# A change to a kernel

A Trainium2 kernel in raw Bass. Each change is traced through the code before it is run; then its result is given, and at the end why.

## The inputs

The reference program's inputs, by name, type and shape:

~~~text
x: float32 [8, 512, 256]
ctx_1024: float32 [8, 512, 256]
L0_attn_Wq: float32 [256, 256]
L0_attn_bq: float32 [256]
L0_attn_Wk: float32 [256, 256]
L0_attn_bk: float32 [256]
L0_attn_Wv: float32 [256, 256]
L0_attn_bv: float32 [256]
L0_attn_Wp: float32 [256, 256]
L0_attn_bp: float32 [256]
L0_xattn_W_Q: float32 [16, 256, 64]
L0_xattn_W_K: float32 [16, 256, 64]
L0_xattn_W_V: float32 [16, 256, 64]
L0_xattn_W_O: float32 [16, 64, 256]
L0_xattn_b_Q: float32 [16, 64]
L0_xattn_b_K: float32 [16, 64]
L0_xattn_b_V: float32 [16, 64]
L0_xattn_b_O: float32 [256]
L0_ffn_Wg: float32 [8, 256]
L0_ffn_W1: float32 [8, 512, 256]
L0_ffn_b1: float32 [8, 512]
L0_ffn_W2: float32 [8, 512, 256]
L0_ffn_b2: float32 [8, 512]
L0_ffn_W3: float32 [8, 256, 512]
L0_ffn_b3: float32 [8, 256]
~~~

## The kernel

This version passes the check below. Parts that the changes do not touch are left out, as marked.

~~~python
from contextlib import ExitStack
import numpy as np
import concourse.bass as bass
from concourse import mybir
F32 = mybir.dt.float32
BF16 = mybir.dt.bfloat16
FP8 = mybir.dt.float8e4
U32 = mybir.dt.uint32
I32 = mybir.dt.int32
ALU = mybir.AluOpType
ACT = mybir.ActivationFunctionType
AX_X = mybir.AxisListType.X
P = 128
NB, SEQ, DIM = 8, 512, 256
TOK = NB * SEQ
TT = SEQ // P
DC = DIM // P
LIN_D = 16
HEADS, HD = 16, 64
PAIRS = HEADS // 2
INNER = HEADS * HD
STEPS = PAIRS * TT
NE, FF, TOPK = 8, 512, 2
FC = FF // P
ROWTILES = TOK // P
MOE_TILES = TOK * TOPK // P + NE - 1
LIST_COLS = MOE_TILES + 2
DUMP = TOK * TOPK
EPS = 1e-5
FAR = 1e30
C_IDENT, C_CAUSAL, C_TRI, C_BLOCK, C_IOTA, C_LANE = 0, P, 2 * P, 3 * P, 4 * P, 5 * P
C_COLS = 5 * P + 8
# ... lines 33 to 43 left out
    t[:, C_LANE + 3] = 2 * np.arange(P) + 2
    t[:, C_LANE + 4] = -0.5
    t[:, C_LANE + 5] = -0.5
    t[:, C_LANE + 6] = -0.5
    t[:, C_LANE + 7] = -0.5
    return t
def at(i, per, k):
    return i * per + k
def decoder_kernel(nc, x, xT, cT, Wq, Wk, Wv, Wp, bq, bk, bv, bp, WQ, WK, WV, WO, bQ, bK, bV, bO,
                   WgT, W1T, b1, W2T, b2, W3T, b3, consts, out):
    x2_d = nc.dram_tensor("x2_rows", (TOK, DIM), F32, kind="Internal").ap()
    y_d = nc.dram_tensor("expert_rows", (DUMP + P, DIM), F32, kind="Internal").ap()
    with ExitStack() as ctx:
        def sb(name, shape, dt=F32):
            return ctx.enter_context(nc.sbuf_tensor(name, shape, dt))
        def sem(name):
            return ctx.enter_context(nc.semaphore(name))
        PS = ctx.enter_context(nc.psum_tensor("PS", [P, 8, 512], F32))
        cst = sb("cst", [P, C_COLS])
        ident = cst[:, C_IDENT:C_IDENT + P]
        ident_b = sb("ident_b", [P, P], BF16)
        causal_b = sb("causal_b", [P, P], BF16)
# ... lines 66 to 69 left out
        w1_sb = sb("w1_sb", [P, NE * DC * FF])
        ARENA = 40 * 1024
        arena = sb("arena", [P, ARENA])
        used = [0, 0]
        def view(stage, *shape, dt=F32):
            n = int(np.prod(shape)) * (4 if dt in (F32, U32, I32) else 2 if dt == BF16 else 1) // 4
            a = used[stage]
            used[stage] += n
            assert used[stage] <= ARENA, used
            v = arena[:, a:a + n]
            if dt != F32:
                v = v.bitcast(dt)
            if len(shape) > 1:
                names = "abc"[:len(shape)]
                v = v.rearrange(f"p ({' '.join(names)}) -> p {' '.join(names)}",
                                **dict(zip(names[1:], shape[1:])))
            return v
# ... lines 87 to 102 left out
        x1q_s = view(0, TT, DIM, dt=FP8)
        x1qT_s = view(0, DC, SEQ, dt=BF16)
        stats, mv, rstd = view(0, TT, 8), view(0, TT, 2), view(0, TT)
        QT, KT = view(0, 2, SEQ), view(0, 2, SEQ)
        V_s = view(0, 2, TT, P)
        ZT = view(0, PAIRS, SEQ)
        prob, pnorm = view(0, 2, 2, SEQ), view(0, 2, 2, SEQ)
        smin, ssum, sinv = view(0, 2, 2), view(0, 2, 2), view(0, 2, 2)
        PT = [view(0, TT, SEQ) for _ in range(4)]
        used[0] -= 4 * TT * SEQ
        kv_s = view(0, TT, 2 * DIM)
        ek_s, rk_s = view(0, TT, DIM), view(0, TT, DIM)
        eq_s, rq_s = view(0, DC, SEQ), view(0, DC, SEQ)
        qe_s, qm_s = view(0, DC, SEQ), view(0, DC, SEQ)
        x2T_s = rk_s.rearrange("p a b -> p (a b)").rearrange("p (a b) -> p a b", a=DC)
        stage_w = [prob.rearrange("p a b c -> p (a b c)"), pnorm.rearrange("p a b c -> p (a b c)")]
        w2_sb = view(1, NE * DC * FF)
        w3_sb = view(1, NE * FC * DIM)
        b1_b, b2_b, b3_b = view(1, NE * FF), view(1, NE * FF), view(1, NE * DIM)
        mark = used[1]
        top = view(1, ROWTILES, NE)
        topi = view(1, ROWTILES, NE, dt=U32)
# ... lines 125 to 128 left out
        before = view(1, ROWTILES, NE)
# ... lines 130 to 146 left out
        xgT = sb("xgT", [P, 2, DIM])
# ... lines 148 to 161 left out
        p_xt, p_proj, p_s, p_t, p_z = sem("x1qT_mm"), sem("proj_mm"), sem("score_mm"), sem("probT_mm"), sem("z_mm")
        p_y2, p_x2t, p_lg = sem("attn_out_mm"), sem("x2T_mm"), sem("logit_mm")
        a_q, a_k, a_m, a_xt, a_kq = sem("q_exp_relu"), sem("k_exp_relu"), sem("kTvW_sb"), sem("x1qT_sb"), sem("KQ_sb")
        a_e, a_t, a_x2t = sem("exp_done"), sem("probT0_sb"), sem("x2T_sb")
# ... lines 166 to 168 left out
        d_min, d_inv, d_t, d_v, d_z, d_x2, d_lg = sem("row_min"), sem("row_inv"), sem("probT1_sb"), sem("V_sb"), sem("Z_sb"), sem("x2_rows_sb"), sem("logits_sb")
        g_ca, g_cq, g_res, g_ve, g_rs, g_n, g_res2 = sem("ctx_added"), sem("ctx_rounded"), sem("x_plus_bias"), sem("var_eps"), sem("rstd"), sem("prob_normed"), sem("x1_plus_bias")
# ... lines 171 to 174 left out
        m_xt, m_xs, m_g, m_v, m_ht, m_o = sem("xgT_mm"), sem("xgT_sb"), sem("g_mm"), sem("v_mm"), sem("hT_mm"), sem("o_mm")
        m_gb, m_vb, m_si_, m_h, m_hs, m_yo = sem("g_bias"), sem("v_bias"), sem("silu"), sem("h_sb"), sem("hT_sb"), sem("yo_sb")
        c_mix, c_pre, c_st, c_mv, c_ve, c_rs, c_o = sem("mix_half"), sem("mix_pre"), sem("mix_stats"), sem("mix_mv"), sem("mix_ve"), sem("mix_rstd"), sem("mix_out")
        s_passed = sem("waits_passed")
        def wait_alone(eng, semaphore, value):
            eng.wait_ge(semaphore, value)
            eng.sem_inc(s_passed, 1)
        def tile(u, k):
            return u * 2 + k, u + k // 2, k % 2
        block = ctx.enter_context(nc.Block())
        ds = bass.ds
        N_WRAW = 12
        raw_w = [(w, wt, k, n) for w, wt in ((WQ, wQ), (WK, wK), (WV, wV)) for k in range(DC) for n in range(2)]
        @block.sync
        def _(sp):
            sp.dma_start(cst[:, :], consts).then_inc(s_const, 16)
            def load_batch(i):
                sp.dma_start(xT_s, xT[:, ds(i * SEQ, SEQ)].rearrange("(c p) t -> p c t", p=P)).then_inc(s_xT, 16)
                sp.dma_start(cT_s, cT[:, ds(i * SEQ, SEQ)].rearrange("(c p) t -> p c t", p=P)).then_inc(s_cT, 16)
                sp.dma_start(xr_s, x[ds(i * SEQ, SEQ), :].rearrange("(a p) d -> p a d", p=P)).then_inc(s_xr, 16)
            for w, dst in ((Wq, wq), (Wk, wk), (Wv, wv), (Wp, wp)):
                sp.dma_start(dst, w.rearrange("(c p) n -> p c n", p=P)).then_inc(s_wlin, 16)
            sp.dma_start(bq_c, bq.rearrange("(c p) -> p c", p=P), allow_slow_non_contiguous=True).then_inc(s_wlin, 16)
            sp.dma_start(bkv_b[:, 0:DIM], bk.partition_broadcast(P)).then_inc(s_wlin, 16)
            sp.dma_start(bkv_b[:, DIM:2 * DIM], bv.partition_broadcast(P)).then_inc(s_wlin, 16)
# ... lines 200 to 214 left out
            def store_x2(i):
                sp.wait_ge(d_x2, at(i, TT, TT))
                sp.dma_start(x2_d[ds(i * SEQ, SEQ), :].rearrange("(a p) d -> p a d", p=P), x2_s).then_inc(s_x2out, 16)
# ... lines 218 to 234 left out
            sp.dma_start(b3_b, b3.partition_broadcast(P)).then_inc(s_w23, 16)
            sp.wait_ge(m_out[0], 16 * ((MOE_TILES + 1) // 2))
            sp.wait_ge(m_out[1], 16 * (MOE_TILES // 2))
            def load_mix(i, h):
                sp.dma_start(yy[:, h], y_d[ds(i * SEQ * TOPK, SEQ * TOPK), :]
                             .rearrange("(a p j) d -> p a (j d)", p=P, j=TOPK)).then_inc(c_in[h], 16)
                sp.dma_start(xx[:, h], x2_d[ds(i * SEQ, SEQ), :].rearrange("(a p) d -> p a d", p=P)).then_inc(c_in[h], 16)
            load_mix(0, 0)
            load_mix(1, 1)
            for i in range(NB):
                sp.wait_ge(c_o, TT * (i + 1))
                sp.dma_start(out[i * SEQ:(i + 1) * SEQ, :].rearrange("(a p) d -> p a d", p=P), oo[:, i % 2]).then_inc(s_out[i % 2], 16)
                if i + 2 < NB:
                    load_mix(i + 2, i % 2)
# ... lines 249 to 251 left out
        def _(pe):
            mm = nc.tensor.matmul
            def linear_attention(i):
# ... lines 255 to 287 left out
                last.then_inc(p_xt, 1)
            def proj_k(i, p):
                if p == 0:
                    pe.wait_ge(g_cq, at(i, 1, 1))
                else:
                    pe.wait_ge(d_v, at(i, PAIRS, p))
                for k in range(DC):
                    last = mm(PS[:, 7, :], wK[:, k, p * P:(p + 1) * P], cq_s[:, k, :], start=k == 0, stop=k == DC - 1)
                last.then_inc(p_proj, 1)
            def proj_q(i, p):
                pe.wait_ge(a_kq, at(i, 2 * PAIRS, 2 * p + 1))
                if p == 0:
                    pe.wait_ge(a_xt, at(i, 1, 1))
                for k in range(DC):
                    last = mm(PS[:, 7, :], wQ[:, k, p * P:(p + 1) * P], x1qT_s[:, k, :], start=k == 0, stop=k == DC - 1)
                last.then_inc(p_proj, 1)
            def proj_v(i, p):
                pe.wait_ge(a_kq, at(i, 2 * PAIRS, 2 * p + 2))
                for t in range(TT):
                    for k in range(DC):
                        last = mm(PS[:, 7, t * P:(t + 1) * P], cq_s[:, k, t * P:(t + 1) * P], wV[:, k, p * P:(p + 1) * P],
                                  start=k == 0, stop=k == DC - 1)
                last.then_inc(p_proj, 1)
            def scores(i, s):
                p, t = divmod(s, TT)
                n = (t + 1) * P
                if t == 0:
                    pe.wait_ge(a_kq, at(i, 2 * PAIRS, 2 * p + 2))
                if s >= 2:
                    pe.wait_ge(a_e, at(i, 2 * STEPS, 2 * (s - 1)))
                for e in range(2):
                    bank = 2 * (s % 2) + e
                    mm(PS[:, bank, 0:n], QT[e * HD:(e + 1) * HD, p % 2, t * P:(t + 1) * P], KT[e * HD:(e + 1) * HD, p % 2, 0:n],
                       start=True, stop=False)
                    last = mm(PS[:, bank, n - P:n], ident_b[:, :], causal_b[:, :], start=False, stop=True)
                last.then_inc(p_s, 1)
            def transposes(i, s):
                p, t = divmod(s, TT)
                pe.wait_ge(g_n, at(i, STEPS, s + 1))
                if s >= 1:
                    pe.wait_ge(a_t, at(i, STEPS, s))
                    pe.wait_ge(d_t, at(i, STEPS, s))
                for e in range(2):
                    for j in range(t + 1):
                        last = nc.tensor.transpose(PS[:, 4 + e, j * P:(j + 1) * P], pnorm[:, s % 2, e, j * P:(j + 1) * P], ident)
                last.then_inc(p_t, 1)
            def weighted(i, p):
                pe.wait_ge(a_t, at(i, STEPS, TT * (p + 1)))
                pe.wait_ge(d_t, at(i, STEPS, TT * (p + 1)))
                pe.wait_ge(d_v, at(i, PAIRS, p + 1))
                if p >= 1:
                    pe.wait_ge(d_z, at(i, PAIRS, p))
                for j in range(TT):
                    for e in range(2):
                        last = mm(PS[e * HD:(e + 1) * HD, 6, j * P:SEQ], V_s[:, p % 2, j, e * HD:(e + 1) * HD],
                                  PT[2 * (p % 2) + e][:, j, j * P:SEQ], start=j == 0, stop=j == TT - 1)
                last.then_inc(p_z, 1)
            def attention(i):
                proj_k(i, 0)
                proj_q(i, 0)
                proj_v(i, 0)
                scores(i, 0)
                scores(i, 1)
                for s in range(STEPS):
                    p, t = divmod(s, TT)
                    if s + 2 < STEPS:
                        scores(i, s + 2)
                    transposes(i, s)
                    if p + 1 < PAIRS and t < 3:
                        (proj_k, proj_q, proj_v)[t](i, p + 1)
                    if t == 0 and p >= 1:
                        weighted(i, p - 1)
                weighted(i, PAIRS - 1)
            def attention_output(i):
                pe.wait_ge(d_z, at(i, PAIRS, PAIRS))
                for t in range(TT):
                    for p in range(PAIRS):
                        last = mm(PS[:, t // 2, (t % 2) * DIM:(t % 2 + 1) * DIM], ZT[:, p, t * P:(t + 1) * P], wO[:, p, :],
                                  start=p == 0, stop=p == PAIRS - 1)
                    last.then_inc(p_y2, 1)
                pe.wait_ge(d_x2, at(i, TT, TT))
                for k in range(DC):
                    for t in range(TT):
                        last = nc.tensor.transpose(PS[:, 2 + k, t * P:(t + 1) * P], x2_s[:, t, k * P:(k + 1) * P], ident)
                last.then_inc(p_x2t, 1)
                pe.wait_ge(a_x2t, at(i, 1, 1))
                for t in range(TT):
                    for k in range(DC):
                        last = mm(PS[:, 4, t * NE:(t + 1) * NE], x2T_s[:, k, t * P:(t + 1) * P], wg[:, k, :],
                                  start=k == 0, stop=k == DC - 1)
                last.then_inc(p_lg, 1)
                pe.wait_ge(d_lg, at(i, 1, 1))
# ... lines 380 to 389 left out
            mm(PS[:, 0, 0:ROWTILES * NE], tri_b[:, :], both_b, start=True, stop=True)
            mm(PS[:, 1, 0:ROWTILES * NE], ones_b[:, :], both_b, start=True, stop=True).then_inc(r_pre, 1)
            for n in range(ROWTILES * TOPK):
                pe.wait_ge(r_hot, n + 2)
                mm(PS[:, 2, 0:2 * LIST_COLS], lane_hot[:, n % 2, :], code_hot[:, n % 2, :],
                   start=n == 0, stop=n == ROWTILES * TOPK - 1).then_inc(r_list, 1)
            def expert_of(s):
                return pe.value_load(expert[0:1, ds(s, 1)], min_val=0, max_val=NE - 1)
            def tokensT(s, nth, h):
                pe.wait_ge(m_in[h], at(nth, 16, 16))
                for k in range(DC):
                    last = nc.tensor.transpose(PS[:, 0, k * P:(k + 1) * P], xg[:, h, k * P:(k + 1) * P], ident)
                last.then_inc(m_xt, 1)
            def up(s, nth, h):
                e = expert_of(s)
                pe.wait_ge(m_xs, at(s, 1, 1))
                for bank, w, done in ((1 + h, w1_sb, m_g), (3 + h, w2_sb, m_v)):
                    for k in range(DC):
                        last = mm(PS[:, bank, :], xgT[:, h, k * P:(k + 1) * P], w[:, ds(e * (DC * FF) + k * FF, FF)],
                                  start=k == 0, stop=k == DC - 1)
                    last.then_inc(done, 1)
            def down(s, nth, h):
                e = expert_of(s)
                pe.wait_ge(m_h, at(s, 1, 1))
                for f in range(FC):
                    last = nc.tensor.transpose(PS[:, 5, f * P:(f + 1) * P], h_s[:, h, f * P:(f + 1) * P], ident)
                last.then_inc(m_ht, 1)
                pe.wait_ge(m_hs, at(s, 1, 1))
                for f in range(FC):
                    last = mm(PS[:, 6, 0:DIM], hT_s[:, f * P:(f + 1) * P], w3_sb[:, ds(e * (FC * DIM) + f * DIM, DIM)],
                              start=f == 0, stop=f == FC - 1)
                last.then_inc(m_o, 1)
            pe.wait_ge(r_tab, 1)
            pe.wait_ge(s_w1, 16)
            pe.wait_ge(s_w23, 16 * 5)
            tokensT(*tile(0, 0))
            up(*tile(0, 0))
            tokensT(*tile(0, 1))
            with pe.Fori(0, (MOE_TILES - 1) // 2) as u:
                for k in (1, 2):
                    up(*tile(u, k))
                    down(*tile(u, k - 1))
                    tokensT(*tile(u, k + 1))
            pe.wait_ge(m_yo, MOE_TILES - 1)
            down(*tile(0, MOE_TILES - 1))
        @block.scalar
        def _(act):
            A = nc.scalar.activation
            def linear_attention(i):
                for m in range(DC):
                    act.wait_ge(p_q, at(i, DC, m + 1))
                    A(eq_s[:, m, :], PS[:, m, :], ACT.Exp, bias=bq_c[:, m:m + 1])
                    A(rq_s[:, m, :], PS[:, m, :], ACT.Relu, bias=bq_c[:, m:m + 1]).then_inc(a_q, 1)
                for t in range(TT):
                    act.wait_ge(d_kv, at(i, TT, t + 1))
                    A(ek_s[:, t, :], kv_s[:, t, 0:DIM], ACT.Exp)
                    A(rk_s[:, t, :], kv_s[:, t, 0:DIM], ACT.Relu).then_inc(a_k, 1)
                act.wait_ge(p_m, at(i, 1, 1))
                A(m_s.rearrange("p a b -> p (a b)"), PS[:, 7, :], ACT.Copy).then_inc(a_m, 1)
            def proj(i, p, which):
                act.wait_ge(p_proj, at(i, 3 * PAIRS, 3 * p + which + 1))
                if which == 0:
                    A(KT[:, p % 2, :], PS[:, 7, :], ACT.Identity, bias=bK_c[:, p:p + 1]).then_inc(a_kq, 1)
                else:
                    A(QT[:, p % 2, :], PS[:, 7, :], ACT.Identity, bias=nbQ[:, p:p + 1], scale=-1.0 / HD ** 0.5).then_inc(a_kq, 1)
            def exps(i, s):
                n = (s % TT + 1) * P
                act.wait_ge(d_min, at(i, STEPS, s + 1))
                for e in range(2):
                    A(prob[:, s % 2, e, 0:n], PS[:, 2 * (s % 2) + e, 0:n], ACT.Exp, bias=smin[:, s % 2, e:e + 1], scale=-1.0,
                      accum_out=ssum[:, s % 2, e:e + 1]).then_inc(a_e, 1)
            def attention(i):
                proj(i, 0, 0)
                act.wait_ge(p_xt, at(i, 1, 1))
                A(x1qT_s, PS[:, 2:4, :], ACT.Copy).then_inc(a_xt, 1)
                proj(i, 0, 1)
                exps(i, 0)
                exps(i, 1)
                for s in range(STEPS):
                    p, t = divmod(s, TT)
                    act.wait_ge(p_t, at(i, STEPS, s + 1))
                    A(PT[2 * (p % 2)][:, 0:t + 1, t * P:(t + 1) * P],
                      PS[:, 4, 0:(t + 1) * P].rearrange("p (a b) -> p a b", b=P), ACT.Copy).then_inc(a_t, 1)
                    if s + 2 < STEPS:
                        exps(i, s + 2)
                    if p + 1 < PAIRS and t < 2:
                        proj(i, p + 1, t)
                act.wait_ge(p_x2t, at(i, 1, 1))
                A(x2T_s, PS[:, 2:4, :], ACT.Copy).then_inc(a_x2t, 1)
            act.wait_ge(s_wlin, 16 * 8)
            act.wait_ge(s_wo, 16 * 6)
            A(nbQ, bQ_c, ACT.Copy, scale=-1.0 / HD ** 0.5).then_inc(s_cb, 1)
            act.wait_ge(s_cb, 4)
            with act.Fori(0, NB) as i:
                linear_attention(i)
                attention(i)
            act.wait_ge(r_d, 3)
            A(gates[:, 1, :], choice[:, 0, :], ACT.Exp).then_inc(r_e, 1)
            def silu(s, nth, h):
                act.wait_ge(m_gb, at(s, 1, 1))
                A(silu_s[:, h, :], g_s[:, h, :], ACT.Silu).then_inc(m_si_, 1)
            def hidden(s, nth, h):
                act.wait_ge(m_ht, at(s, 1, 1))
                A(hT_s, PS[:, 5, :], ACT.Copy).then_inc(m_hs, 1)
            silu(*tile(0, 0))
            with act.Fori(0, (MOE_TILES - 1) // 2) as u:
                for k in (1, 2):
                    silu(*tile(u, k))
                    hidden(*tile(u, k - 1))
            hidden(*tile(0, MOE_TILES - 1))
        @block.vector
        def _(ve):
            V = nc.vector
            def layer_stats(n0, pre, st, mvt, done_pre, done_st, done_mv):
                for t in range(TT):
                    ve.wait_ge(done_pre, n0 + t + 1)
                    V.bn_stats(st[:, t, 0:6], pre[:, t, :]).then_inc(done_st, 1)
                for t in range(TT):
                    wait_alone(ve, done_st, n0 + t + 1)
                    V.bn_aggr(mvt[:, t, :], st[:, t, 0:6]).then_inc(done_mv, 1)
            def linear_attention(i):
# ... lines 511 to 513 left out
                for t in range(TT):
                    ve.wait_ge(a_k, at(i, TT, t + 1))
                    V.scalar_tensor_tensor(k_s[:, t, :], ek_s[:, t, :], 1.0, rk_s[:, t, :], ALU.min, ALU.add).then_inc(d_kf, 1)
                ve.wait_ge(a_q, at(i, DC, DC))
                V.scalar_tensor_tensor(q_s, eq_s, 1.0, rq_s, ALU.min, ALU.add).then_inc(d_qf, 1)
                ve.wait_ge(p_bd, at(i, 1, 1))
                V.tensor_tensor(bd_s, PS[:, 6, 0:DIM].rearrange("p (a b) -> p a b", b=P),
                                cst[:, C_BLOCK:C_BLOCK + P].unsqueeze(1).to_broadcast([P, DC, P]), ALU.mult).then_inc(d_bd, 1)
                ve.wait_ge(s_cT, at(i, 16, 16))
                V.tensor_scalar(qe_s.bitcast(U32), cT_s.bitcast(U32), 0x7F800000, None, ALU.bitwise_and).then_inc(d_ce, 1)
                ve.wait_ge(d_ce, at(i, 1, 1))
                V.tensor_scalar(qm_s, qe_s, 2.0 ** -6, 1.5 * 2.0 ** 20, ALU.max, ALU.mult).then_inc(d_cm, 1)
                ve.wait_ge(g_res, at(i, 1, 1))
                for t in range(TT):
# ... lines 528 to 532 left out
                for t in range(TT):
                    V.tensor_scalar(x1q_s[:, t, :], pre_s[:, t, :], mv[:, t, 0:1], rstd[:, t:t + 1], ALU.subtract, ALU.mult,
                                    saturate=False).then_inc(d_xq, 1)
                for t in range(TT):
                    V.tensor_scalar(x1_s[:, t, :], pre_s[:, t, :], mv[:, t, 0:1], rstd[:, t:t + 1], ALU.subtract, ALU.mult)\
                     .then_inc(d_x1, 1)
            def proj_v(i, p):
                ve.wait_ge(p_proj, at(i, 3 * PAIRS, 3 * p + 3))
                V.tensor_tensor(V_s[:, p % 2], PS[:, 7, :].rearrange("p (a b) -> p a b", b=P),
                                bV_b[:, p * P:(p + 1) * P].unsqueeze(1).to_broadcast([P, TT, P]), ALU.add).then_inc(d_v, 1)
            def row_min(i, s):
                n = (s % TT + 1) * P
                ve.wait_ge(p_s, at(i, STEPS, s + 1))
                V.tensor_reduce(smin[:, s % 2, :], PS[:, 2 * (s % 2):2 * (s % 2) + 2, 0:n], AX_X, ALU.min).then_inc(d_min, 1)
            def row_inv(i, s):
                ve.wait_ge(a_e, at(i, 2 * STEPS, 2 * s + 2))
                V.reciprocal(sinv[:, s % 2, :], ssum[:, s % 2, :]).then_inc(d_inv, 1)
            def z_rows(i, p):
                ve.wait_ge(p_z, at(i, PAIRS, p + 1))
                V.tensor_copy(ZT[:, p, :], PS[:, 6, :]).then_inc(d_z, 1)
            def attention(i):
                proj_v(i, 0)
                row_min(i, 0)
                row_min(i, 1)
                row_inv(i, 0)
                for s in range(STEPS):
                    p, t = divmod(s, TT)
                    if s + 1 < STEPS:
                        row_inv(i, s + 1)
                    if s + 2 < STEPS:
                        row_min(i, s + 2)
                    ve.wait_ge(p_t, at(i, STEPS, s + 1))
                    V.tensor_copy(PT[2 * (p % 2) + 1][:, 0:t + 1, t * P:(t + 1) * P],
                                  PS[:, 5, 0:(t + 1) * P].rearrange("p (a b) -> p a b", b=P)).then_inc(d_t, 1)
                    if p + 1 < PAIRS and t == 2:
                        proj_v(i, p + 1)
                    if t == 0 and p >= 1:
                        z_rows(i, p - 1)
                z_rows(i, PAIRS - 1)
            def attention_output(i):
                ve.wait_ge(g_res2, at(i, 1, 1))
                for t in range(TT):
                    ve.wait_ge(p_y2, at(i, TT, t // 2 * 2 + 2))
                    V.tensor_tensor(x1_s[:, t, :], PS[:, t // 2, (t % 2) * DIM:(t % 2 + 1) * DIM], res_s[:, t, :],
                                    ALU.add).then_inc(d_pre, 1)
                layer_stats(at(i, 2 * TT, TT), x1_s, stats, mv, d_pre, d_st, d_mv)
                ve.wait_ge(g_rs, at(i, 2, 2))
                wait_alone(ve, s_x2out, at(i, 16, 16))
                for t in range(TT):
                    V.tensor_scalar(x2_s[:, t, :], x1_s[:, t, :], mv[:, t, 0:1], rstd[:, t:t + 1], ALU.subtract, ALU.mult)\
                     .then_inc(d_x2, 1)
                ve.wait_ge(p_lg, at(i, 1, 1))
                V.tensor_copy(logits[:, ds(i * TT, TT), :], PS[:, 4, 0:TT * NE].rearrange("p (a b) -> p a b", b=NE))\
                 .then_inc(d_lg, 1)
            ve.wait_ge(s_const, 16)
            V.tensor_copy(ident_b[:, :], ident)
            V.tensor_copy(causal_b[:, :], cst[:, C_CAUSAL:C_CAUSAL + P]).then_inc(s_cb, 1)
            V.memset(ones_b[:, :], 1.0).then_inc(s_cb, 1)
            V.tensor_copy(tri_b[:, :], cst[:, C_TRI:C_TRI + P]).then_inc(s_cb, 1)
# ... lines 592 to 614 left out
            def done(ins):
                ins.then_inc(r_d, 1)
                step[0] += 1
                ve.wait_ge(r_d, step[0])
# ... lines 619 to 678 left out
            for n in range(ROWTILES * TOPK):
# ... lines 680 to 686 left out
                V.tensor_scalar(code_hot[:, n % 2, LIST_COLS:], cst[:, C_IOTA:C_IOTA + LIST_COLS], tile_f[:, col:col + 1],
                                float(t), ALU.is_equal, ALU.mult).then_inc(r_hot, 1)
            ve.wait_ge(r_list, ROWTILES * TOPK)
            done(V.tensor_copy(hi_s, PS[:, 2, LIST_COLS:2 * LIST_COLS]))
# ... lines 691 to 698 left out
            V.tensor_copy(hi_s, expert_f).then_inc(r_tab, 1)
            def expert_of(s):
                return ve.value_load(expert[0:1, ds(s, 1)], min_val=0, max_val=NE - 1)
            def tokensT(s, nth, h):
                ve.wait_ge(m_xt, at(s, 1, 1))
                V.tensor_copy(xgT[:, h, :], PS[:, 0, 0:DIM]).then_inc(m_xs, 1)
            def gated(s, nth, h):
                e = expert_of(s)
                ve.wait_ge(m_g, at(s, 1, 1))
                V.tensor_tensor(g_s[:, h, :], PS[:, 1 + h, :], b1_b[:, ds(e * FF, FF)], ALU.add).then_inc(m_gb, 1)
                ve.wait_ge(m_v, at(s, 1, 1))
                V.tensor_tensor(v_s[:, h, :], PS[:, 3 + h, :], b2_b[:, ds(e * FF, FF)], ALU.add).then_inc(m_vb, 1)
                ve.wait_ge(m_si_, at(s, 1, 1))
                ve.wait_ge(m_vb, at(s, 1, 1))
                V.tensor_tensor(h_s[:, h, :], silu_s[:, h, :], v_s[:, h, :], ALU.mult).then_inc(m_h, 1)
            def rows_out(s, nth, h, wait=True):
                e = expert_of(s)
                ve.wait_ge(m_o, at(s, 1, 1))
                if wait:
                    ve.wait_ge(m_out[h], nth * 16)
                V.tensor_tensor(yo[:, h, :], PS[:, 6, 0:DIM], b3_b[:, ds(e * DIM, DIM)], ALU.add).then_inc(m_yo, 1)
            ve.wait_ge(s_w23, 16 * 5)
            tokensT(*tile(0, 0))
            gated(*tile(0, 0))
            tokensT(*tile(0, 1))
            for k in (1, 2):
                gated(*tile(0, k))
                rows_out(*tile(0, k - 1), wait=False)
                tokensT(*tile(0, k + 1))
            with ve.Fori(1, (MOE_TILES - 1) // 2) as u:
                for k in (1, 2):
                    gated(*tile(u, k))
                    rows_out(*tile(u, k - 1))
                    tokensT(*tile(u, k + 1))
            rows_out(*tile(0, MOE_TILES - 1))
            for i in range(NB):
                h = i % 2
                ve.wait_ge(c_in[h], 32 * (i // 2 + 1))
                for t in range(TT):
                    V.scalar_tensor_tensor(zz[:, h, t, :], yy[:, h, t, 0:DIM], gates[:, 0, i * TT + t:i * TT + t + 1], xx[:, h, t, :],
                                           ALU.mult, ALU.add).then_inc(c_mix, 1)
                for t in range(TT):
                    ve.wait_ge(c_mix, i * TT + t + 1)
                    V.scalar_tensor_tensor(xx[:, h, t, :], yy[:, h, t, DIM:2 * DIM], gates[:, 1, i * TT + t:i * TT + t + 1],
                                           zz[:, h, t, :], ALU.mult, ALU.add).then_inc(c_pre, 1)
                layer_stats(i * TT, xx[:, h], stats4, mv4, c_pre, c_st, c_mv)
                ve.wait_ge(c_rs, i + 1)
# ... lines 746 to 751 left out
        def _(po):
            G = nc.gpsimd
            half = cst[:, C_LANE + 4:C_LANE + 8]
            def rsqrt(out_, mvt, ve_sem, n, done):
                G.tensor_scalar(out_, mvt[:, :, 1], EPS, 1.0, ALU.add, ALU.mult).then_inc(ve_sem, 1)
                wait_alone(po, ve_sem, n)
                G.tensor_tensor(out_, out_, half, ALU.pow).then_inc(done, 1)
            po.wait_ge(s_const, 16)
            po.wait_ge(s_wlin, 16 * 8)
            po.wait_ge(s_wo, 16 * 6)
            with po.Fori(0, NB) as i:
                po.wait_ge(s_xr, at(i, 16, 16))
                G.tensor_tensor(res_s, xr_s, bp_b.unsqueeze(1).to_broadcast([P, TT, DIM]), ALU.add).then_inc(g_res, 1)
                po.wait_ge(d_cm, at(i, 1, 1))
                G.tensor_tensor(qe_s, cT_s, qm_s, ALU.add).then_inc(g_ca, 1)
                po.wait_ge(g_ca, at(i, 1, 1))
                G.tensor_tensor(cq_s, qe_s, qm_s, ALU.subtract).then_inc(g_cq, 1)
                wait_alone(po, d_mv, at(i, 2 * TT, TT))
                rsqrt(rstd, mv, g_ve, at(i, 2, 1), g_rs)
                for s in range(STEPS):
                    n = (s % TT + 1) * P
                    wait_alone(po, d_inv, at(i, STEPS, s + 1))
                    for e in range(2):
                        last = G.tensor_scalar(pnorm[:, s % 2, e, 0:n], prob[:, s % 2, e, 0:n], sinv[:, s % 2, e:e + 1], 1.0,
                                               ALU.mult, ALU.mult)
                    last.then_inc(g_n, 1)
                    if s == 1:
                        po.wait_ge(d_x1, at(i, TT, TT))
                        G.tensor_tensor(res_s, x1_s, bO_b.unsqueeze(1).to_broadcast([P, TT, DIM]), ALU.add).then_inc(g_res2, 1)
                wait_alone(po, d_mv, at(i, 2 * TT, 2 * TT))
                rsqrt(rstd, mv, g_ve, at(i, 2, 2), g_rs)
            def gather(s, nth, h):
                G.tensor_copy(g_idx[:, h:h + 1], gather_l[:, ds(s, 1)]).then_inc(m_gi, 1)
                wait_alone(po, m_gi, at(s, 1, 1))
                G.indirect_dma_start(out=xg[:, h, :], out_offset=None, in_=x2_d,
                                     in_offset=bass.IndirectOffsetOnAxis(ap=g_idx[:, h:h + 1], axis=0)).then_inc(m_in[h], 16)
            def scatter(s, nth, h, first=False, second=False):
                if not (first or second):
                    po.wait_ge(m_out[h], nth * 16)
                G.tensor_copy(s_idx[:, h:h + 1], scatter_l[:, ds(s, 1)]).then_inc(m_si, 1)
                po.wait_ge(m_si, at(s, 1, 1))
                if not first:
                    po.wait_ge(m_out[1 - h], (nth + h) * 16)
                wait_alone(po, m_yo, at(s, 1, 1))
                G.indirect_dma_start(out=y_d, out_offset=bass.IndirectOffsetOnAxis(ap=s_idx[:, h:h + 1], axis=0),
                                     in_=yo[:, h, :], in_offset=None).then_inc(m_out[h], 16)
            def transposed(s, nth, h):
                po.wait_ge(m_xt, at(s, 1, 1))
            po.wait_ge(r_tab, 1)
            po.wait_ge(s_x2out, 16 * (NB + 1))
            gather(*tile(0, 0))
            gather(*tile(0, 1))
# ... lines 804 to 814 left out
            scatter(*tile(0, MOE_TILES - 1))
            po.wait_ge(m_in[0], 16 * ((LIST_COLS + 1) // 2))
            po.wait_ge(m_in[1], 16 * (LIST_COLS // 2))
            for i in range(NB):
                po.wait_ge(c_mv, TT * (i + 1))
                rsqrt(rstd4, mv4, c_ve, i + 1, c_rs)
_IN = ["x", "xT", "cT", "Wq", "Wk", "Wv", "Wp", "bq", "bk", "bv", "bp", "WQ", "WK", "WV", "WO", "bQ", "bK", "bV", "bO",
       "WgT", "W1T", "b1", "W2T", "b2", "W3T", "b3", "consts"]
def kernel(x, ctx_1024, L0_attn_Wq, L0_attn_bq, L0_attn_Wk, L0_attn_bk, L0_attn_Wv, L0_attn_bv, L0_attn_Wp, L0_attn_bp,
# ... lines 824 to 829 left out
    def cols(w):
        return np.asarray(w).transpose(1, 0, 2).reshape(DIM, INNER)
    arrays = dict(
        x=x.reshape(TOK, DIM), xT=x.reshape(TOK, DIM).T, cT=ctx_1024.reshape(TOK, DIM).T,
        Wq=L0_attn_Wq, Wk=L0_attn_Wk, Wv=L0_attn_Wv, Wp=L0_attn_Wp, bq=L0_attn_bq, bk=L0_attn_bk, bv=L0_attn_bv, bp=L0_attn_bp,
        WQ=cols(L0_xattn_W_Q), WK=cols(L0_xattn_W_K), WV=cols(L0_xattn_W_V), WO=np.asarray(L0_xattn_W_O).reshape(INNER, DIM),
# ... lines 836 to 842 left out
    args = {n: nc.dram_tensor(f"in_{n}", a.shape, mybir.dt.from_np(a.dtype), kind="ExternalInput").ap() for n, a in arrays.items()}
    out = nc.dram_tensor("out_rows", (TOK, DIM), F32, kind="ExternalOutput").ap()
# ... lines 845 to 848 left out
~~~

## The check

Each version is built for the chip and then run in the instruction-level simulator with its race detector on. The run must end, and the outputs must be finite and agree with the reference within bounds. A version can fail by a data race, a semaphore race, a deadlock, NaN or inf, wrong values, a read of memory that it has not written, or a refusal by the build. The simulator fills memory that was never written with NaN and refuses most reads of bytes that still belong to an earlier tile.

## Change 1, to the kernel above

~~~diff
--- before.py
+++ after.py
@@ -19,7 +19,8 @@
 HEADS, HD = 16, 64
 PAIRS = HEADS // 2
 INNER = HEADS * HD
-STEPS = PAIRS * TT
+UNITS = HEADS * TT
+ORDER = (3, 0, 2, 1)
 NE, FF, TOPK = 8, 512, 2
 FC = FF // P
 ROWTILES = TOK // P
@@ -47,6 +48,8 @@
     t[:, C_LANE + 6] = -0.5
     t[:, C_LANE + 7] = -0.5
     return t
+def unit(u):
+    return u // (2 * TT), ORDER[u // 2 % TT], u % 2
 def at(i, per, k):
     return i * per + k
 def decoder_kernel(nc, x, xT, cT, Wq, Wk, Wv, Wp, bq, bk, bv, bp, WQ, WK, WV, WO, bQ, bK, bV, bO,
@@ -106,8 +109,8 @@
         QT, KT = view(0, 2, SEQ), view(0, 2, SEQ)
         V_s = view(0, 2, TT, P)
         ZT = view(0, PAIRS, SEQ)
-        prob, pnorm = view(0, 2, 2, SEQ), view(0, 2, 2, SEQ)
-        smin, ssum, sinv = view(0, 2, 2), view(0, 2, 2), view(0, 2, 2)
+        prob, pnorm = view(0, 4, SEQ), view(0, 4, SEQ)
+        smin, ssum, sinv = view(0, 4), view(0, 4), view(0, 4)
         PT = [view(0, TT, SEQ) for _ in range(4)]
         used[0] -= 4 * TT * SEQ
         kv_s = view(0, TT, 2 * DIM)
@@ -115,7 +118,7 @@
         eq_s, rq_s = view(0, DC, SEQ), view(0, DC, SEQ)
         qe_s, qm_s = view(0, DC, SEQ), view(0, DC, SEQ)
         x2T_s = rk_s.rearrange("p a b -> p (a b)").rearrange("p (a b) -> p a b", a=DC)
-        stage_w = [prob.rearrange("p a b c -> p (a b c)"), pnorm.rearrange("p a b c -> p (a b c)")]
+        stage_w = [prob.rearrange("p a b -> p (a b)"), pnorm.rearrange("p a b -> p (a b)")]
         w2_sb = view(1, NE * DC * FF)
         w3_sb = view(1, NE * FC * DIM)
         b1_b, b2_b, b3_b = view(1, NE * FF), view(1, NE * FF), view(1, NE * DIM)
@@ -308,32 +311,28 @@
                         last = mm(PS[:, 7, t * P:(t + 1) * P], cq_s[:, k, t * P:(t + 1) * P], wV[:, k, p * P:(p + 1) * P],
                                   start=k == 0, stop=k == DC - 1)
                 last.then_inc(p_proj, 1)
-            def scores(i, s):
-                p, t = divmod(s, TT)
+            def scores(i, u):
+                p, t, e = unit(u)
                 n = (t + 1) * P
-                if t == 0:
+                if u % (2 * TT) == 0:
                     pe.wait_ge(a_kq, at(i, 2 * PAIRS, 2 * p + 2))
-                if s >= 2:
-                    pe.wait_ge(a_e, at(i, 2 * STEPS, 2 * (s - 1)))
-                for e in range(2):
-                    bank = 2 * (s % 2) + e
-                    mm(PS[:, bank, 0:n], QT[e * HD:(e + 1) * HD, p % 2, t * P:(t + 1) * P], KT[e * HD:(e + 1) * HD, p % 2, 0:n],
-                       start=True, stop=False)
-                    last = mm(PS[:, bank, n - P:n], ident_b[:, :], causal_b[:, :], start=False, stop=True)
-                last.then_inc(p_s, 1)
-            def transposes(i, s):
-                p, t = divmod(s, TT)
-                pe.wait_ge(g_n, at(i, STEPS, s + 1))
-                if s >= 1:
-                    pe.wait_ge(a_t, at(i, STEPS, s))
-                    pe.wait_ge(d_t, at(i, STEPS, s))
-                for e in range(2):
-                    for j in range(t + 1):
-                        last = nc.tensor.transpose(PS[:, 4 + e, j * P:(j + 1) * P], pnorm[:, s % 2, e, j * P:(j + 1) * P], ident)
+                if u >= 4:
+                    pe.wait_ge(a_e, at(i, UNITS, u - 3))
+                bank = u % 4
+                mm(PS[:, bank, 0:n], QT[e * HD:(e + 1) * HD, p % 2, t * P:(t + 1) * P], KT[e * HD:(e + 1) * HD, p % 2, 0:n],
+                   start=True, stop=False)
+                mm(PS[:, bank, n - P:n], ident_b[:, :], causal_b[:, :], start=False, stop=True).then_inc(p_s, 1)
+            def transposes(i, u):
+                p, t, e = unit(u)
+                pe.wait_ge(g_n, at(i, UNITS, u + 1))
+                if u >= 2:
+                    pe.wait_ge((a_t, d_t)[e], at(i, UNITS // 2, u // 2))
+                for j in range(t + 1):
+                    last = nc.tensor.transpose(PS[:, 4 + e, j * P:(j + 1) * P], pnorm[:, u % 4, j * P:(j + 1) * P], ident)
                 last.then_inc(p_t, 1)
             def weighted(i, p):
-                pe.wait_ge(a_t, at(i, STEPS, TT * (p + 1)))
-                pe.wait_ge(d_t, at(i, STEPS, TT * (p + 1)))
+                pe.wait_ge(a_t, at(i, UNITS // 2, TT * (p + 1)))
+                pe.wait_ge(d_t, at(i, UNITS // 2, TT * (p + 1)))
                 pe.wait_ge(d_v, at(i, PAIRS, p + 1))
                 if p >= 1:
                     pe.wait_ge(d_z, at(i, PAIRS, p))
@@ -346,16 +345,16 @@
                 proj_k(i, 0)
                 proj_q(i, 0)
                 proj_v(i, 0)
-                scores(i, 0)
-                scores(i, 1)
-                for s in range(STEPS):
-                    p, t = divmod(s, TT)
-                    if s + 2 < STEPS:
-                        scores(i, s + 2)
-                    transposes(i, s)
-                    if p + 1 < PAIRS and t < 3:
-                        (proj_k, proj_q, proj_v)[t](i, p + 1)
-                    if t == 0 and p >= 1:
+                for u in range(4):
+                    scores(i, u)
+                for u in range(UNITS):
+                    p, n = divmod(u, 2 * TT)
+                    if u + 4 < UNITS:
+                        scores(i, u + 4)
+                    transposes(i, u)
+                    if p + 1 < PAIRS and n in (0, 1, 2):
+                        (proj_k, proj_q, proj_v)[n](i, p + 1)
+                    if n == 1 and p >= 1:
                         weighted(i, p - 1)
                 weighted(i, PAIRS - 1)
             def attention_output(i):
@@ -400,20 +399,25 @@
                 for k in range(DC):
                     last = nc.tensor.transpose(PS[:, 0, k * P:(k + 1) * P], xg[:, h, k * P:(k + 1) * P], ident)
                 last.then_inc(m_xt, 1)
-            def up(s, nth, h):
+            def up(s, h, bank, w, done):
                 e = expert_of(s)
+                for k in range(DC):
+                    last = mm(PS[:, bank + h, :], xgT[:, h, k * P:(k + 1) * P], w[:, ds(e * (DC * FF) + k * FF, FF)],
+                              start=k == 0, stop=k == DC - 1)
+                last.then_inc(done, 1)
+            def up_g(s, nth, h):
                 pe.wait_ge(m_xs, at(s, 1, 1))
-                for bank, w, done in ((1 + h, w1_sb, m_g), (3 + h, w2_sb, m_v)):
-                    for k in range(DC):
-                        last = mm(PS[:, bank, :], xgT[:, h, k * P:(k + 1) * P], w[:, ds(e * (DC * FF) + k * FF, FF)],
-                                  start=k == 0, stop=k == DC - 1)
-                    last.then_inc(done, 1)
-            def down(s, nth, h):
-                e = expert_of(s)
+                up(s, h, 1, w1_sb, m_g)
+            def up_v(s, nth, h):
+                up(s, h, 3, w2_sb, m_v)
+            def hiddenT(s, nth, h):
                 pe.wait_ge(m_h, at(s, 1, 1))
                 for f in range(FC):
                     last = nc.tensor.transpose(PS[:, 5, f * P:(f + 1) * P], h_s[:, h, f * P:(f + 1) * P], ident)
                 last.then_inc(m_ht, 1)
+            def down(s, nth, h, bank_read, value):
+                e = expert_of(s)
+                pe.wait_ge(bank_read, value)
                 pe.wait_ge(m_hs, at(s, 1, 1))
                 for f in range(FC):
                     last = mm(PS[:, 6, 0:DIM], hT_s[:, f * P:(f + 1) * P], w3_sb[:, ds(e * (FC * DIM) + f * DIM, DIM)],
@@ -423,15 +427,18 @@
             pe.wait_ge(s_w1, 16)
             pe.wait_ge(s_w23, 16 * 5)
             tokensT(*tile(0, 0))
-            up(*tile(0, 0))
+            up_g(*tile(0, 0))
             tokensT(*tile(0, 1))
+            up_v(*tile(0, 0))
             with pe.Fori(0, (MOE_TILES - 1) // 2) as u:
                 for k in (1, 2):
-                    up(*tile(u, k))
-                    down(*tile(u, k - 1))
+                    up_g(*tile(u, k))
+                    hiddenT(*tile(u, k - 1))
                     tokensT(*tile(u, k + 1))
-            pe.wait_ge(m_yo, MOE_TILES - 1)
-            down(*tile(0, MOE_TILES - 1))
+                    up_v(*tile(u, k))
+                    down(*tile(u, k - 1), m_xs, at(tile(u, k + 1)[0], 1, 1))
+            hiddenT(*tile(0, MOE_TILES - 1))
+            down(*tile(0, MOE_TILES - 1), m_yo, MOE_TILES - 1)
         @block.scalar
         def _(act):
             A = nc.scalar.activation
@@ -452,28 +459,31 @@
                     A(KT[:, p % 2, :], PS[:, 7, :], ACT.Identity, bias=bK_c[:, p:p + 1]).then_inc(a_kq, 1)
                 else:
                     A(QT[:, p % 2, :], PS[:, 7, :], ACT.Identity, bias=nbQ[:, p:p + 1], scale=-1.0 / HD ** 0.5).then_inc(a_kq, 1)
-            def exps(i, s):
-                n = (s % TT + 1) * P
-                act.wait_ge(d_min, at(i, STEPS, s + 1))
-                for e in range(2):
-                    A(prob[:, s % 2, e, 0:n], PS[:, 2 * (s % 2) + e, 0:n], ACT.Exp, bias=smin[:, s % 2, e:e + 1], scale=-1.0,
-                      accum_out=ssum[:, s % 2, e:e + 1]).then_inc(a_e, 1)
+            def exps(i, u):
+                n = (unit(u)[1] + 1) * P
+                if u >= 4:
+                    act.wait_ge(g_n, at(i, UNITS, u - 3))
+                act.wait_ge(d_min, at(i, UNITS, u + 1))
+                A(prob[:, u % 4, 0:n], PS[:, u % 4, 0:n], ACT.Exp, bias=smin[:, u % 4:u % 4 + 1], scale=-1.0,
+                  accum_out=ssum[:, u % 4:u % 4 + 1]).then_inc(a_e, 1)
             def attention(i):
                 proj(i, 0, 0)
                 act.wait_ge(p_xt, at(i, 1, 1))
                 A(x1qT_s, PS[:, 2:4, :], ACT.Copy).then_inc(a_xt, 1)
                 proj(i, 0, 1)
-                exps(i, 0)
-                exps(i, 1)
-                for s in range(STEPS):
-                    p, t = divmod(s, TT)
-                    act.wait_ge(p_t, at(i, STEPS, s + 1))
-                    A(PT[2 * (p % 2)][:, 0:t + 1, t * P:(t + 1) * P],
-                      PS[:, 4, 0:(t + 1) * P].rearrange("p (a b) -> p a b", b=P), ACT.Copy).then_inc(a_t, 1)
-                    if s + 2 < STEPS:
-                        exps(i, s + 2)
-                    if p + 1 < PAIRS and t < 2:
-                        proj(i, p + 1, t)
+                for u in range(4):
+                    exps(i, u)
+                for u in range(UNITS):
+                    p, t, e = unit(u)
+                    n = u % (2 * TT)
+                    if e == 0:
+                        act.wait_ge(p_t, at(i, UNITS, u + 1))
+                        A(PT[2 * (p % 2)][:, 0:t + 1, t * P:(t + 1) * P],
+                          PS[:, 4, 0:(t + 1) * P].rearrange("p (a b) -> p a b", b=P), ACT.Copy).then_inc(a_t, 1)
+                    if u + 4 < UNITS:
+                        exps(i, u + 4)
+                    if p + 1 < PAIRS and n in (0, 1):
+                        proj(i, p + 1, n)
                 act.wait_ge(p_x2t, at(i, 1, 1))
                 A(x2T_s, PS[:, 2:4, :], ACT.Copy).then_inc(a_x2t, 1)
             act.wait_ge(s_wlin, 16 * 8)
@@ -494,8 +504,8 @@
             silu(*tile(0, 0))
             with act.Fori(0, (MOE_TILES - 1) // 2) as u:
                 for k in (1, 2):
+                    hidden(*tile(u, k - 1))
                     silu(*tile(u, k))
-                    hidden(*tile(u, k - 1))
             hidden(*tile(0, MOE_TILES - 1))
         @block.vector
         def _(ve):
@@ -540,33 +550,35 @@
                 ve.wait_ge(p_proj, at(i, 3 * PAIRS, 3 * p + 3))
                 V.tensor_tensor(V_s[:, p % 2], PS[:, 7, :].rearrange("p (a b) -> p a b", b=P),
                                 bV_b[:, p * P:(p + 1) * P].unsqueeze(1).to_broadcast([P, TT, P]), ALU.add).then_inc(d_v, 1)
-            def row_min(i, s):
-                n = (s % TT + 1) * P
-                ve.wait_ge(p_s, at(i, STEPS, s + 1))
-                V.tensor_reduce(smin[:, s % 2, :], PS[:, 2 * (s % 2):2 * (s % 2) + 2, 0:n], AX_X, ALU.min).then_inc(d_min, 1)
-            def row_inv(i, s):
-                ve.wait_ge(a_e, at(i, 2 * STEPS, 2 * s + 2))
-                V.reciprocal(sinv[:, s % 2, :], ssum[:, s % 2, :]).then_inc(d_inv, 1)
+            def row_min(i, u):
+                n = (unit(u)[1] + 1) * P
+                ve.wait_ge(p_s, at(i, UNITS, u + 1))
+                V.tensor_reduce(smin[:, u % 4:u % 4 + 1], PS[:, u % 4, 0:n], AX_X, ALU.min).then_inc(d_min, 1)
+            def row_inv(i, u):
+                ve.wait_ge(a_e, at(i, UNITS, u + 1))
+                V.reciprocal(sinv[:, u % 4:u % 4 + 1], ssum[:, u % 4:u % 4 + 1]).then_inc(d_inv, 1)
             def z_rows(i, p):
                 ve.wait_ge(p_z, at(i, PAIRS, p + 1))
                 V.tensor_copy(ZT[:, p, :], PS[:, 6, :]).then_inc(d_z, 1)
             def attention(i):
                 proj_v(i, 0)
-                row_min(i, 0)
-                row_min(i, 1)
+                for u in range(4):
+                    row_min(i, u)
                 row_inv(i, 0)
-                for s in range(STEPS):
-                    p, t = divmod(s, TT)
-                    if s + 1 < STEPS:
-                        row_inv(i, s + 1)
-                    if s + 2 < STEPS:
-                        row_min(i, s + 2)
-                    ve.wait_ge(p_t, at(i, STEPS, s + 1))
-                    V.tensor_copy(PT[2 * (p % 2) + 1][:, 0:t + 1, t * P:(t + 1) * P],
-                                  PS[:, 5, 0:(t + 1) * P].rearrange("p (a b) -> p a b", b=P)).then_inc(d_t, 1)
-                    if p + 1 < PAIRS and t == 2:
+                for u in range(UNITS):
+                    p, t, e = unit(u)
+                    n = u % (2 * TT)
+                    if u + 1 < UNITS:
+                        row_inv(i, u + 1)
+                    if u + 4 < UNITS:
+                        row_min(i, u + 4)
+                    if e == 1:
+                        ve.wait_ge(p_t, at(i, UNITS, u + 1))
+                        V.tensor_copy(PT[2 * (p % 2) + 1][:, 0:t + 1, t * P:(t + 1) * P],
+                                      PS[:, 5, 0:(t + 1) * P].rearrange("p (a b) -> p a b", b=P)).then_inc(d_t, 1)
+                    if p + 1 < PAIRS and n == 2:
                         proj_v(i, p + 1)
-                    if t == 0 and p >= 1:
+                    if n == 1 and p >= 1:
                         z_rows(i, p - 1)
                 z_rows(i, PAIRS - 1)
             def attention_output(i):
@@ -702,10 +714,12 @@
             def tokensT(s, nth, h):
                 ve.wait_ge(m_xt, at(s, 1, 1))
                 V.tensor_copy(xgT[:, h, :], PS[:, 0, 0:DIM]).then_inc(m_xs, 1)
-            def gated(s, nth, h):
+            def gate_bias(s, nth, h):
                 e = expert_of(s)
                 ve.wait_ge(m_g, at(s, 1, 1))
                 V.tensor_tensor(g_s[:, h, :], PS[:, 1 + h, :], b1_b[:, ds(e * FF, FF)], ALU.add).then_inc(m_gb, 1)
+            def gated(s, nth, h):
+                e = expert_of(s)
                 ve.wait_ge(m_v, at(s, 1, 1))
                 V.tensor_tensor(v_s[:, h, :], PS[:, 3 + h, :], b2_b[:, ds(e * FF, FF)], ALU.add).then_inc(m_vb, 1)
                 ve.wait_ge(m_si_, at(s, 1, 1))
@@ -719,17 +733,20 @@
                 V.tensor_tensor(yo[:, h, :], PS[:, 6, 0:DIM], b3_b[:, ds(e * DIM, DIM)], ALU.add).then_inc(m_yo, 1)
             ve.wait_ge(s_w23, 16 * 5)
             tokensT(*tile(0, 0))
+            gate_bias(*tile(0, 0))
+            tokensT(*tile(0, 1))
             gated(*tile(0, 0))
-            tokensT(*tile(0, 1))
             for k in (1, 2):
+                gate_bias(*tile(0, k))
+                tokensT(*tile(0, k + 1))
                 gated(*tile(0, k))
                 rows_out(*tile(0, k - 1), wait=False)
-                tokensT(*tile(0, k + 1))
             with ve.Fori(1, (MOE_TILES - 1) // 2) as u:
                 for k in (1, 2):
+                    gate_bias(*tile(u, k))
+                    tokensT(*tile(u, k + 1))
                     gated(*tile(u, k))
                     rows_out(*tile(u, k - 1))
-                    tokensT(*tile(u, k + 1))
             rows_out(*tile(0, MOE_TILES - 1))
             for i in range(NB):
                 h = i % 2
@@ -768,14 +785,12 @@
                 G.tensor_tensor(cq_s, qe_s, qm_s, ALU.subtract).then_inc(g_cq, 1)
                 wait_alone(po, d_mv, at(i, 2 * TT, TT))
                 rsqrt(rstd, mv, g_ve, at(i, 2, 1), g_rs)
-                for s in range(STEPS):
-                    n = (s % TT + 1) * P
-                    wait_alone(po, d_inv, at(i, STEPS, s + 1))
-                    for e in range(2):
-                        last = G.tensor_scalar(pnorm[:, s % 2, e, 0:n], prob[:, s % 2, e, 0:n], sinv[:, s % 2, e:e + 1], 1.0,
-                                               ALU.mult, ALU.mult)
-                    last.then_inc(g_n, 1)
-                    if s == 1:
+                for u in range(UNITS):
+                    n = (unit(u)[1] + 1) * P
+                    wait_alone(po, d_inv, at(i, UNITS, u + 1))
+                    G.tensor_scalar(pnorm[:, u % 4, 0:n], prob[:, u % 4, 0:n], sinv[:, u % 4:u % 4 + 1], 1.0,
+                                    ALU.mult, ALU.mult).then_inc(g_n, 1)
+                    if u == 3:
                         po.wait_ge(d_x1, at(i, TT, TT))
                         G.tensor_tensor(res_s, x1_s, bO_b.unsqueeze(1).to_broadcast([P, TT, DIM]), ALU.add).then_inc(g_res2, 1)
                 wait_alone(po, d_mv, at(i, 2 * TT, 2 * TT))
~~~

### Trace

**Step 1. Hunks in order.**
- Constants: `STEPS` (32) goes; `UNITS = HEADS * TT` = 64 and `ORDER = (3, 0, 2, 1)` come.
- `unit(u)` gives pair, row tile and head half.
- `prob, pnorm` become `[4, SEQ]`; `smin, ssum, sinv` become 4 columns; `stage_w` is re-flattened.
- PE: `scores`, `transposes` and `attention` go per unit, `weighted` stays per pair: banks `u % 4`, 4+e, 6, 7; semaphores p_s, p_t, a_e, a_t, d_t, g_n.
- PE experts: `up` splits into `up_g` and `up_v`; `hiddenT` leaves `down`, which takes a bank-6 wait.
- ACT: `exps` per unit with a new g_n wait; PT copy only for e == 0; `hidden` before `silu`.
- DVE: `row_min`, `row_inv` per unit; PT copy only for e == 1; `gated` splits; `tokensT` moves forward.
- Pool: one `pnorm` op per unit; the residual add moves to u == 3.

**Step 2. Sizes and shapes.** `prob` was 2·2·512 = 2048 words and is now 4·512 = 2048. The small buffers keep 4 words each, so the arena does not grow. `stage_w` still yields 2048 columns. `row_min` reduces `[P, n]` into `[P, 1]`, and the pointer operands `smin`, `sinv` are `[P, 1]`: legal forms on SBUF and PSUM for their engines. Pool touches only SBUF.

**Step 3. Counts per batch.** p_s, d_min, a_e, d_inv, g_n and p_t each get 64, matching `at(i, UNITS, …)`. a_t and d_t get one per even or odd unit, 32, matching `UNITS // 2`. `weighted(i, p)` waits for TT·(p+1): four row tiles per pair. Each semaphore is raised from a single engine.

**Step 4. Score banks 0 to 3.** Does `scores(u)` overwrite a bank still being read? It waits `a_e >= u - 3`, so exps(u-4) is done, and that exp waited for d_min of the same unit. For u = 4 this is a_e 1; for u = 63 it is a_e 60. Units 2 and 3 use the x1qT banks, but `proj_q(i, 0)` waits on a_xt first. The group opens with start=True over 0:n, and the mask adds at n-P:n; readers take 0:n only. This closes.

**Step 5. The four small slots.** `smin[u%4]` is rewritten after p_s(u+1), which implies exps(u-4). `prob` and `ssum` are rewritten by exps(u) after `act.wait_ge(g_n, at(i, UNITS, u - 3))`; Pool has then finished unit u-4 and row_inv(u-4) lies before that. `sinv` is rewritten after a_e(u+1), behind the same g_n wait. For u < 4 of the next batch, ACT has passed `p_x2t`, which lies behind all earlier use.

**Step 6. `pnorm`: Pool has no wait on p_t.** Can it overwrite slot u % 4 while PE transposes unit u-4? The p_s path gives only transposes(u-5), since scores(u) precedes transposes(u-4). The d_inv path is better: row_inv(u) is issued in DVE trip u-1. If u is odd, trip u-2 waited p_t ≥ u-1. If u is even, trip u-3 waited p_t ≥ u-2. For u = 4, row_inv(4) is in trip 3, after trip 1 waited p_t ≥ 2; unit 0 is transposed. For u = 63, p_t ≥ 62 is known and 60 suffices. The d_inv wait carries this to Pool.

**Step 7. Banks 4 and 5, PT.** Transposes(u) waits `(a_t, d_t)[e] >= u // 2`: u = 2 needs a_t 1 and u = 63 needs d_t 31, the copy of u-2. PT of pair p reuses the buffer of p-2; weighted(p-2) is issued at unit 8(p-1)+1 and p_t for 8p comes later. The Trainium skill's TensorE page says matmuls start and complete in program order. `weighted` waits for all four row tiles, so `ORDER` has no effect on completeness: block j reads tiles j to 3.

**Step 8. Bank 7, KT, V_s.** proj_k(p+1) at unit 8p is issued after scores(8p+4), hence after every score of pair p-1. proj_v(p+1) at 8p+2 follows weighted(p-1) at 8p+1, which read the same V slot. The bank-7 waits on d_v and a_kq are unchanged.

**Step 9. Can attention lock?** PE trip 8p: scores(8p+4) needs exps(8p), issued in ACT trip 8p-4. Transposes(8p) needs Pool 8p, from row_inv in DVE trip 8p-1. ACT trip 8p: exps(8p+4) needs row_min from DVE trip 8p, fed by those scores, and g_n 8p+1. Its projection then needs proj_k(p+1), issued in PE trip 8p. PE trip 8p+1 needs that result for proj_q, then weighted(p-1). DVE trip 8p+1 reaches z_rows(p-1) after its d_t. DVE trip 8p+2 waits for proj_v, issued in PE trip 8p+2, whose a_kq comes from ACT trip 8p+1. Scores(8p+8) are issued at 8p+4, after both projections. No cycle. In the last pair the conditions drop out on every engine alike. The residual add at u == 3 follows g_n of unit 3, and d_x1 comes before DVE attention.

**Step 10. Expert banks.** MOE_TILES is 71, so 35 trips. PE trip s: up_g(s), hiddenT(s-1), tokensT(s+1), up_v(s), down(s-1). DVE: gate_bias(s), tokensT(s+1), gated(s), rows_out(s-1).
- Bank 0: up_g(s) waits m_xs s+1 before tokensT(s+1) writes.
- Banks 1+h: that m_xs follows gate_bias(s-2) on DVE.
- Banks 3+h: up_v has no wait of its own; the same m_xs lies in DVE trip s-1, after gated(s-2).
- Bank 5: down(s-2) waited m_hs, so hidden(s-2) has read it.
- Bank 6: down(s-1) waits m_xs s+2, and tokensT(s+1) follows rows_out(s-2). For s = 2 it waits m_xs 4, after rows_out(0). The last down waits m_yo 70, which is rows_out(69).

**Step 11. Expert SBUF slots.** xgT[(s+1)%2] is rewritten after tokensT(s+1) on PE, behind up_v(s-1). h_s by gated(s) follows m_v(s+1), behind hiddenT(s-1). g_s by gate_bias(s) follows gated(s-2), which waited m_si_. silu_s follows m_gb(s+1), behind gated(s-2). hT_s is rewritten after m_ht, behind down(s-2).

**Step 12. Can the experts lock?** hiddenT(s-1) needs gated(s-1), which needs up_v(s-1) in the previous PE trip and silu(s-1) in the previous ACT trip. ACT takes hidden(s-1) before silu(s); hidden depends on nothing from silu(s). down(s-1) now depends on gather(s+1). The Pool loop is partly left out, but its closing waits count 37 and 36 gathers, 73 in all, two past the last tile; the printed lines show no dependence back from scatter(s-1). The first trip, gate_bias(0), tokensT(1), gated(0), matches PE's up_g(0), tokensT(1), up_v(0).

**Step 13. Added loads.** `expert_of` is called once more per tile on PE and DVE. The printed lines show no register limit, and each call is on its own engine.

**Step 14. Weighing.** kernel and linear_attention lines left out are not judged. No place remains open. The riskiest new access is Pool's write of `pnorm[:, u % 4, 0:n]`, closed by DVE's `ve.wait_ge(p_t, at(i, UNITS, u + 1))` on odd units ahead of row_inv. The forecast is that the version passes.

Verdict before the run: it passes the check (chance of passing: 86 in 100).

### Result

The version passed the check.

## Why change 1 passed

A near version failed with a data race:

~~~text
RaceCondition: Single-core race (core 0)
WRITE(arena) without proper synchronization with prior op READ(arena) which is Pool instruction #12, but this WRITE is only synchronized with Pool instructions through #11.
Prior Instruction I-4074 :  PL TensorScalarPtr out=[dt.float32@arena_set+30294:[[40960, 128], [1, 512]]] in=[dt.float32@arena_set+28246:[[40960, 128], [1, 512]], dt.float32@arena_set+31839:[[40960, 128], [1, 1]], 1] op0=AluOpType.mult reverse0=False op1=AluOpType.mult reverse1=False apply_transpose=False is_tensor_scalar_addr=False is_scalar_tensor_tensor=False is_tensor_tensor_scan=False negate_second_output=False  update:S[prob_normed]++1
[cut]
~~~

From that version to this one:

~~~diff
--- before.py
+++ after.py
@@ -416,6 +416,7 @@
                     last = nc.tensor.transpose(PS[:, 5, f * P:(f + 1) * P], h_s[:, h, f * P:(f + 1) * P], ident)
                 last.then_inc(m_ht, 1)
-            def down(s, nth, h):
+            def down(s, nth, h, bank_read, value):
                 e = expert_of(s)
+                pe.wait_ge(bank_read, value)
                 pe.wait_ge(m_hs, at(s, 1, 1))
                 for f in range(FC):
@@ -436,9 +437,7 @@
                     tokensT(*tile(u, k + 1))
                     up_v(*tile(u, k))
-                    pe.wait_ge(m_xs, at(tile(u, k + 1)[0], 1, 1))
-                    down(*tile(u, k - 1))
+                    down(*tile(u, k - 1), m_xs, at(tile(u, k + 1)[0], 1, 1))
             hiddenT(*tile(0, MOE_TILES - 1))
-            pe.wait_ge(m_yo, MOE_TILES - 1)
-            down(*tile(0, MOE_TILES - 1))
+            down(*tile(0, MOE_TILES - 1), m_yo, MOE_TILES - 1)
         @block.scalar
         def _(act):
@@ -463,4 +462,6 @@
             def exps(i, u):
                 n = (unit(u)[1] + 1) * P
+                if u >= 4:
+                    act.wait_ge(g_n, at(i, UNITS, u - 3))
                 act.wait_ge(d_min, at(i, UNITS, u + 1))
                 A(prob[:, u % 4, 0:n], PS[:, u % 4, 0:n], ACT.Exp, bias=smin[:, u % 4:u % 4 + 1], scale=-1.0,
~~~

The easiest place to break is `prob` slot reuse. Before the change, every ACT trip waited on `p_t` for step s before `exps(i, s + 2)`. `transposes` waits on `g_n`, so Pool had already read that slot. Now ACT waits on `p_t` only `if e == 0`; odd units lose that link. `act.wait_ge(g_n, at(i, UNITS, u - 3))` restores it: exps(u) follows Pool's read of unit u-4.

The near version lacks this wait. The printed read starts at 28246 and its scalar at 31839, 3593 apart. With `prob` and `pnorm` at 2048 words each and `smin` and `ssum` at 4 each, that fits slot 1 only. Its width of 512 means row tile 3, so likely unit 1. The message cuts off the writer; likely exps(5). Its wait on d_min 6 leads through scores(5), issued after transposes(0), which proves g_n 1 only. ACT's own p_t wait in trip 0 proves the same. Pool's next unit is uncovered, matching "only synchronized with Pool instructions through #11" against #12. With the line, exps(5) waits for g_n 2.

The rule, from the message and the code: a write into a reused slot needs a wait chain covering the last read by another engine.

The trace in hindsight. The forecast was right. Step 5 decided it: it quotes the `g_n` wait and draws from it that "Pool has then finished unit u-4", which is exactly what the near version lacked. Step 14 named Pool's write of `pnorm` as the riskiest access; its closure through `p_t` on odd DVE trips holds, but the near version broke on the neighbouring `prob` slot, and step 5 did not say that ACT's `p_t` wait had vanished on odd units. Step 12 leaned on the partly unprinted Pool loop, and step 13 on an unseen register limit; the pass settles both for this build and simulation. What a chip does was not run.

To carry over. When a loop is split into finer units and an engine keeps a wait on only some of them, check for each unit that every reused slot's last reader on another engine is still covered by a wait chain.
